# A change to a kernel

A Trainium2 kernel in raw Bass. Each change is traced through the code before it is run; then its result is given, and at the end why.

## The inputs

From the reference program:

~~~python
kernel_name = 'mk_adj_preln_d4_adj_r2_3ebd68'
~~~

The reference program's inputs, by name, type and shape:

~~~text
x: float32 [128, 64, 256]
adj: float32 [64, 64]
L0_gnn_Wq: float32 [256, 256]
L0_gnn_bq: float32 [256]
L0_gnn_Wk: float32 [256, 256]
L0_gnn_bk: float32 [256]
L0_gnn_Wv: float32 [256, 256]
L0_gnn_bv: float32 [256]
L0_gnn_Wo: float32 [256, 256]
L0_gnn_bo: float32 [256]
L1_gnn_w_qkv: float32 [256, 768]
L1_gnn_w_proj: float32 [256, 256]
L1_gnn_b_proj: float32 [256]
L1_gnn_ln_gamma: float32 [256]
L1_gnn_ln_beta: float32 [256]
L2_gnn_W: float32 [256, 256]
L2_gnn_a: float32 [512, 1]
L2_gnn_beta: float32 [1]
L3_gnn_w3_w: float32 [256, 512]
L3_gnn_w3_b: float32 [256]
L3_gnn_u3_w: float32 [256, 256]
L3_gnn_u3_b: float32 [256]
L3_gnn_w4_w: float32 [256, 512]
L3_gnn_w4_b: float32 [256]
L3_gnn_w5_w: float32 [256, 512]
L3_gnn_w5_b: float32 [256]
L3_gnn_u5_w: float32 [256, 256]
L3_gnn_u5_b: float32 [256]
~~~

## The kernel

This version passes the check below. Parts that the changes do not touch are left out, as marked.

~~~python
import concourse.bass as bass
from concourse import mybir
from contextlib import ExitStack
import numpy as np
F32 = mybir.dt.float32
F32R = mybir.dt.float32r
ALU = mybir.AluOpType
ACT = mybir.ActivationFunctionType
AX = mybir.AxisListType
B, N, D = 128, 64, 256
HEADS = 8
HD = D // HEADS
P = 128
EPS = 1e-5
ALPHA = 0.2
TILES = B * N // P
CT = 4
CW = CT * P
CHUNKS = TILES // CT
FT = D // P
# ... lines 21 to 23 left out
def wait(eng, sem, count):
    if not isinstance(count, int) or count > 0:
        eng.wait_ge(sem, count)
# ... lines 27 to 30 left out
def exists(chunk):
    return not isinstance(chunk, int) or 0 <= chunk < CHUNKS
# ... lines 33 to 43 left out
def f32(ap):
    return ap.bitcast(F32)
class Parts:
    def __init__(self, ctx, nc, name, shape):
        self.hi = ctx.enter_context(nc.sbuf_tensor(name + "_hi", shape, F32R))
        self.lo = ctx.enter_context(nc.sbuf_tensor(name + "_lo", shape, F32R))
# ... lines 50 to 54 left out
        last = pe.matmul(out, s, m, start=(begins and n == 0),
                         stop=(ends and n == len(terms) - 1))
# ... lines 57 to 63 left out
class LayerNorm:
    def __init__(self, nc, ctx, tag, x, ident, transposed=True):
        def sb(name, shape, dt=F32):
            return ctx.enter_context(nc.sbuf_tensor(f"{tag}_{name}", shape, dt))
        def sem(name):
            return ctx.semaphore(nc, f"{tag}_{name}")
        self.x, self.ident = x, ident
        self.stats = sb("stats", [P, CT, 6])
        self.mean_var = sb("mean_var", [P, CT, 2])
        self.var_eps = sb("var_eps", [P, CT])
        self.rstd = sb("rstd", [P, CT])
        self.minus_half = sb("minus_half", [P, CT])
        self.eps = sb("eps", [P, CT])
        self.carrier = sb("carrier", [P, 1])
# ... lines 78 to 80 left out
        self.bn_done = sem("bn_done")
        self.stats_ready = sem("stats_ready")
        self.half_ready = sem("half_ready")
        self.var_ready = sem("var_ready")
        self.rstd_ready = sem("rstd_ready")
        self.xn_ready = sem("xn_ready")
        self.xT_ready = sem("xT_ready")
        self.hT_hi_ready = sem("hT_hi_ready")
        self.hT_lo_ready = sem("hT_lo_ready")
    def dve_carry(self, dve, sem, count):
        dve.wait_ge(sem, count)
        dve.memset(self.carrier[:], 0.0)
    def dve_stats(self, dve, c):
        for t in range(CT):
            last = dve.bn_stats(self.stats[:, t, :], self.x[:, bass.ds(c * CT + t, 1), :])
        last.then_inc(self.bn_done, 1)
        self.dve_carry(dve, self.bn_done, c + 1)
        for t in range(CT):
            last = dve.bn_aggr(self.mean_var[:, t, :], self.stats[:, t, :])
        last.then_inc(self.stats_ready, 1)
    def pool_setup(self, pool):
        pool.memset(self.minus_half[:], -0.5).then_inc(self.half_ready, 1)
        pool.memset(self.eps[:], EPS).then_inc(self.half_ready, 1)
        pool.wait_ge(self.half_ready, 2)
    def pool_rstd(self, pool, c):
        pool.wait_ge(self.stats_ready, c + 1)
        pool.tensor_tensor(self.var_eps[:], self.mean_var[:, :, 1], self.eps[:], ALU.add)\
            .then_inc(self.var_ready, 1)
        pool.wait_ge(self.var_ready, c + 1)
        pool.tensor_tensor(self.rstd[:], self.var_eps[:], self.minus_half[:], ALU.pow)\
            .then_inc(self.rstd_ready, 1)
    def dve_normalise(self, dve, c):
        dve.wait_ge(self.rstd_ready, c + 1)
        wait(dve, self.xT_ready, c * FT)
        for t in range(CT):
            last = dve.tensor_scalar(self.xn[:, t:t + 1, :], self.x[:, bass.ds(c * CT + t, 1), :],
                                     self.mean_var[:, t, 0:1], self.rstd[:, t:t + 1],
                                     ALU.subtract, ALU.mult)
        last.then_inc(self.xn_ready, 1)
    def pe_transpose(self, pe, c, f, bank):
        pe.wait_ge(self.xn_ready, c + 1)
        for t in range(CT):
            last = pe.transpose(bank[:, t * P:(t + 1) * P], self.xn[:, t, f * P:(f + 1) * P], self.ident[:])
        last.then_inc(self.xT_ready, 1)
    def act_high(self, act, c, f, bank):
        act.wait_ge(self.xT_ready, c * FT + f + 1)
        act.activation(self.hT.hi[:, f, :], bank, ACT.Relu).then_inc(self.hT_hi_ready, 1)
    def dve_low(self, dve, c, f, bank):
        dve.wait_ge(self.hT_hi_ready, c * FT + f + 1)
        dve.scalar_tensor_tensor(self.hT.lo[:, f, :], bank, 0.0, f32(self.hT.hi[:, f, :]),
                                 ALU.max, ALU.subtract).then_inc(self.hT_lo_ready, 1)
def attention_phase(nc, tag, x, ident, psum, w, first_load=None, tail_norm=None):
    scores, ring = psum
# ... lines 134 to 136 left out
    with Phase(nc) as ctx:
        def sb(name, shape, dt=F32):
            return ctx.enter_context(nc.sbuf_tensor(f"{tag}_{name}", shape, dt))
        def sem(name):
            return ctx.semaphore(nc, f"{tag}_{name}")
        ln = LayerNorm(nc, ctx, tag, x, ident)
        hT = ln.hT
        names = ["q", "k", "v", "o"]
        parts = {n: Parts(ctx, nc, f"{tag}_w{n}", [P, FT, D]) for n in names}
# ... lines 146 to 151 left out
        qT = sb("qT", [P, FT, CW])
        kT = sb("kT", [P, FT, CW])
# ... lines 154 to 159 left out
        oT = Parts(ctx, nc, f"{tag}_oT", [P, FT, CW])
        if tail_norm:
# ... lines 162 to 168 left out
            beta = sb("beta", [P, D])
        w_loaded = [sem(f"w{n}_loaded") for n in names]
        small_loaded = sem("small_loaded")
# ... lines 172 to 193 left out
        x_done = sem("x_done")
        if tail_norm:
            o_bn = sem("o_bn")
            o_mv_ready = sem("o_mv_ready")
            o_var_ready = sem("o_var_ready")
            o_rstd_ready = sem("o_rstd_ready")
# ... lines 200 to 205 stand in the diff
        X_CUTS = [0, 1, 3, CHUNKS]
        small = [(adj2[0:N, :], w["adj"]), (adj2[N:P, :], w["adj"]), (out_bias[:], spread_rows(w["bo"], P))]
        if "bq" in w:
            small += [(col_bias[:, n, :], load_columns(w[b])) for n, b in enumerate(("bq", "bk", "bv"))]
        if tail_norm:
            small += [(gamma[:], spread_rows(tail_norm["gamma"], P)), (beta[:], spread_rows(tail_norm["beta"], P))]
# ... lines 212 to 219 left out
        with nc.Block() as block:
            @block.sync
            def _(sp):
# ... lines 223 to 227 left out
                for dst, src in small:
                    sp.dma_start(dst, src).then_inc(small_loaded, 16)
                sp.dma_start(stage[:, 3, :, :], w["wo"]).then_inc(w_loaded[3], 16)
                if first_load is not None:
                    for n in (1, 2):
                        a, b = X_CUTS[n] * CT, X_CUTS[n + 1] * CT
                        sp.dma_start(x[:, a:b, :], xs[:, a:b, :]).then_inc(x_loaded[n], 16)
# ... lines 235 to 244 stand in the diff
                    pool.tensor_tensor(sr, sr, mx[:, r, :].unsqueeze(2).to_broadcast([P, CT * 2, N]),
                                       ALU.subtract).then_inc(s_shifted, 1)
                def normalise(i, par, r):
                    pool.wait_ge(p_rtotal, i * R + r + 1)
                    sr = s[:, par, r, :, :, :].rearrange("p t m k -> p (t m) k")
                    pool.tensor_tensor(sr, sr, rtotal[:, r, :].unsqueeze(2).to_broadcast([P, CT * 2, N]),
                                       ALU.mult).then_inc(p_ready, 1)
                def body(i, par):
                    if isinstance(i, int) and i == -1:
                        ln.pool_rstd(pool, 0)
                        ln.pool_rstd(pool, 1)
# ... lines 256 to 259 left out
                        shift(i, par, 2)
                        shift(i, par, 3)
                    if tail_norm and exists(i - 3):
                        c = i - 3
                        pool.wait_ge(o_n_ready, c + 1)
# ... lines 265 to 270 stand in the diff
                        normalise(i, par, 0)
                    if tail_norm and exists(i - 2):
                        c = i - 2
                        pool.wait_ge(o_mv_ready, c + 1)
                        pool.tensor_tensor(o_var[:], o_mv[:, :, 1], ln.eps[:], ALU.add)\
                            .then_inc(o_var_ready, 1)
                        pool.wait_ge(o_var_ready, c + 1)
                        pool.tensor_tensor(o_rstd[:], o_var[:], ln.minus_half[:], ALU.pow)\
                            .then_inc(o_rstd_ready, 1)
                    if exists(i + 2):
                        ln.pool_rstd(pool, i + 2)
                    if exists(i):
                        normalise(i, par, 1)
                        normalise(i, par, 2)
                    if not tail_norm and exists(i - 1):
                        pool.wait_ge(ln.xn_ready, i)
                        xc = x[:, bass.ds((i - 1) * CT, CT), :]
                        pool.tensor_tensor(xc, xc, out_bias[:].unsqueeze(1).to_broadcast([P, CT, D]),
                                           ALU.add).then_inc(x_biased, 1)
                    if tail_norm and exists(i - 2):
                        xc = x[:, bass.ds((i - 2) * CT, CT), :]
                        pool.tensor_tensor(xc, xc, o[:], ALU.add).then_inc(x_plus_o, 1)
                    if exists(i):
                        normalise(i, par, 3)
                iterations(pool, body, 3 if tail_norm else 1)
            @block.scalar
            def _(act):
                for n in range(len(names)):
                    act.wait_ge(w_loaded[n], 16)
                    act.activation(parts[names[n]].hi[:], stage[:, n, :, :], ACT.Copy).then_inc(w_hi_ready, 1)
                if "bq" in w:
                    act.wait_ge(small_loaded, 16 * len(small))
                def exponential(i, par, r):
                    act.wait_ge(s_shifted, i * R + r + 1)
                    sr = s[:, par, r, :, :, :]
                    act.activation(sr, sr, ACT.Exp).then_inc(p_exp, 1)
                def copy_v(i, par, g):
                    act.wait_ge(v_ready, i * 2 + g + 1)
                    vb = ring[:, 2 + g, :].rearrange("p (t c) -> p t c", t=2)
                    for m in range(2):
                        for gr in range(2):
                            last = act.activation(
                                v[m * N:(m + 1) * N, par, 2 * g:2 * g + 2, gr, :],
                                vb[gr * N:(gr + 1) * N, :, m * P:(m + 1) * P], ACT.Copy)
                    last.then_inc(v_copied, 1)
                def body(i, par):
# ... lines 317 to 321 left out
                    if exists(i - 1):
                        for r in range(R):
                            act.wait_ge(pT_ready, (i - 1) * R + r + 1)
                            act.activation(pT[:, r, :, :].rearrange("p t q -> p (t q)"), ring[:, r, :],
                                           ACT.Copy).then_inc(pT_copied, 1)
                    if exists(i + 1):
                        for f in range(FT):
                            ln.act_high(act, i + 1, f, ring[:, f, :])
# ... lines 330 to 332 left out
                    if exists(i - 1):
                        for m in range(FT):
                            act.wait_ge(oT_ready, (i - 1) * FT + m + 1)
                            if "bq" in w:
                                ins = act.activation(oT.hi[:, m, :], ring[:, 2 + m, :], ACT.Identity,
                                                     bias=col_bias[:, 2, m:m + 1])
                            else:
                                ins = act.activation(oT.hi[:, m, :], ring[:, 2 + m, :], ACT.Copy)
                            ins.then_inc(oT_hi_ready, 1)
                    if exists(i + 1):
                        c = i + 1
                        for n, dst in enumerate((qT, kT)):
                            for m in range(FT):
                                act.wait_ge(qk_ready, c * 2 * FT + n * FT + m + 1)
                                if "bq" in w:
                                    ins = act.activation(dst[:, m, :], ring[:, 2 * n + m, :], ACT.Identity,
                                                         bias=col_bias[:, n, m:m + 1])
                                else:
                                    ins = act.activation(dst[:, m, :], ring[:, 2 * n + m, :], ACT.Copy)
# ... lines 352 to 354 left out
            def _(dve):
                def chunk_loaded(c):
                    if first_load is not None and isinstance(c, int) and c in X_CUTS:
                        dve.wait_ge(x_loaded[X_CUTS.index(c)], 16)
                chunk_loaded(0)
                ln.dve_stats(dve, 0)
                for n in range(len(names)):
                    dve.wait_ge(w_hi_ready, n + 1)
                    dve.tensor_tensor(parts[names[n]].lo[:], stage[:, n, :, :], f32(parts[names[n]].hi[:]),
                                      ALU.subtract).then_inc(w_lo_ready, 1)
                    if n == 0:
                        ln.dve_normalise(dve, 0)
                        dve.wait_ge(small_loaded, 16 * len(small))
                        if w["fill"] == "additive":
                            dve.tensor_scalar(mask1[:], adj2[:], -1.0, 1.0, ALU.mult, ALU.add)\
                                .then_inc(mask_steps, 1)
                            dve.wait_ge(mask_steps, 1)
                            dve.tensor_scalar(mask[:], mask1[:], -1e9, None, ALU.mult)\
                                .then_inc(mask_steps, 1)
                        else:
                            dve.tensor_scalar(mask[:], adj2[:], 0.0, MASKED, ALU.is_equal, ALU.mult)\
# ... lines 376 to 379 left out
                def mask_and_max(i, par, r):
                    dve.wait_ge(s_ready, i * R + r + 1)
                    dve.scalar_tensor_tensor(
                        sr(par, r), scores[:, r, :].rearrange("p (a k) -> p a k", k=N), SCALE,
                        mask[:].unsqueeze(1).to_broadcast([P, CT * 2, N]),
                        ALU.mult, ALU.add).then_inc(s_masked, 1)
# ... lines 386 to 392 left out
                def take_out(c, g):
                    dve.wait_ge(out_ready, c * 2 + g + 1)
                    ob = ring[:, g, :].rearrange("p (t c) -> p t c", t=2)
                    if tail_norm:
                        dve.tensor_tensor(o[:, 2 * g:2 * g + 2, :], ob,
                                          out_bias[:].unsqueeze(1).to_broadcast([P, 2, D]),
                                          ALU.add).then_inc(x_done, 1)
                    else:
                        xc = x[:, bass.ds(c * CT + 2 * g, 2), :]
                        dve.tensor_tensor(xc, xc, ob, ALU.add).then_inc(x_done, 1)
                def body(i, par):
# ... lines 404 to 412 left out
                    if exists(i - 2):
# ... lines 414 to 416 left out
                        else:
                            wait(dve, x_plus_o, c)
                            wait(dve, o_n_ready, c)
# ... lines 420 to 426 left out
                    if tail_norm and exists(i - 2):
                        c = i - 2
                        dve.wait_ge(x_done, c * 2 + 2)
# ... lines 430 to 447 left out
                    if exists(i - 1):
                        c = i - 1
                        for m in range(FT):
# ... lines 451 to 455 left out
                            else:
                                ins = dve.tensor_tensor(oT.lo[:, m, :], ring[:, 2 + m, :],
                                                        f32(oT.hi[:, m, :]), ALU.subtract)
# ... lines 459 to 462 left out
                    if tail_norm and exists(i - 3):
# ... lines 464 to 466 left out
                        xc = x[:, bass.ds(c * CT, CT), :]
                        dve.tensor_tensor(xc, xc, o_n[:], ALU.add).then_inc(x_final, 1)
                    if tail_norm and exists(i - 2):
                        c = i - 2
                        dve.wait_ge(o_rstd_ready, c + 1)
                        wait(dve, x_final, c)
                        for t in range(CT):
                            last = dve.tensor_scalar(o_n[:, t, :], o[:, t, :], o_mv[:, t, 0:1],
                                                     o_rstd[:, t:t + 1], ALU.subtract, ALU.mult)
                        last.then_inc(o_n_ready, 1)
                    if exists(i + 2):
                        ln.dve_normalise(dve, i + 2)
                iterations(dve, body, 3 if tail_norm else 2)
            @block.tensor
            def _(pe):
                def columns(parts_, m):
                    return [pair(parts_, slice(None), k, slice(m * P, (m + 1) * P)) for k in range(FT)]
                hT_moving = [pair(hT, slice(None), k, slice(None)) for k in range(FT)]
                def scores_of(i, r):
                    rows = slice(r * HD, (r + 1) * HD)
                    for t in range(CT):
                        for m in range(2):
                            for g in range(2):
                                tok = slice(t * P + g * N, t * P + (g + 1) * N)
# ... lines 491 to 494 left out
                def rows_product(stationary, weight, bank, g, signal):
                    for t in (2 * g, 2 * g + 1):
                        stat = [pair(stationary, slice(None), k, slice(t * P, (t + 1) * P)) for k in range(FT)]
                        mov = [pair(weight, slice(None), k, slice(None)) for k in range(FT)]
                        last = product(pe, ring[:, bank, (t % 2) * D:(t % 2 + 1) * D], stat, mov)
                    last.then_inc(signal, 1)
                def body(i, par):
# ... lines 502 to 506 left out
                    if exists(i):
                        pe.wait_ge(qk_copied, (i + 1) * 2 * FT)
                        wait(pe, s_masked, i * R)
# ... lines 510 to 512 left out
                    if exists(i):
                        scores_of(i, 1)
                        if isinstance(i, int) and i == 0:
                            pe.wait_ge(w_lo_ready, 4)
                        rows_product(hT, parts["v"], 2, 0, v_ready)
                        scores_of(i, 2)
                        rows_product(hT, parts["v"], 3, 1, v_ready)
                        scores_of(i, 3)
                    if exists(i - 1):
                        c = i - 1
                        for r in range(R):
                            if r < 2:
                                wait(pe, x_done, (i - 2) * 2 + r + 1)
# ... lines 526 to 528 left out
                            for t in range(CT):
                                last = pe.transpose(
                                    ring[:, r, t * P:(t + 1) * P],
                                    s[:, 1 - par, r, t, :, :].rearrange("p m k -> p (m k)"), ident[:])
                            last.then_inc(pT_ready, 1)
                    if exists(i + 1):
                        for f in range(FT):
                            if exists(i - 1):
                                pe.wait_ge(pT_copied, (i - 1) * R + f + 1)
                            ln.pe_transpose(pe, i + 1, f, ring[:, f, :])
                    if exists(i - 1):
                        c = i - 1
                        wait_apart(pe, pT_copied, i * R)
                        for m in range(FT):
                            rows = slice(m * N, (m + 1) * N)
                            for t in range(CT):
                                for g in range(2):
                                    for r in range(R):
                                        tok = slice(t * P + g * N, t * P + (g + 1) * N)
# ... lines 548 to 552 left out
                    if exists(i + 1):
                        c = i + 1
                        for n, name in enumerate(("q", "k")):
                            if isinstance(i, int) and i == -1:
                                pe.wait_ge(w_lo_ready, n + 1)
                            if n == 0:
                                pe.wait_ge(ln.hT_lo_ready, FT * (c + 1))
                            elif isinstance(i, int) and i == 0:
# ... lines 561 to 566 left out
                iterations(pe, body, 2)
def graph_attention_phase(nc, x, ident, psum, a, next_weights):
    wide, ring = psum
    WX = D + 2
    with Phase(nc) as ctx:
        def sb(name, shape, dt=F32):
# ... lines 573 to 580 stand in the diff
        a_rows = sb("a_rows", [P, 2, D])
        wa_terms = sb("wa_terms", [P, 2, FT, D])
        adj2 = sb("adj2", [P, N])
        beta = sb("beta", [P, 1])
        hw = sb("hw", [P, 2, CT, WX])
        e = sb("e", [P, CT, N])
        e_lrelu = sb("e_lrelu", [P, CT, N])
        mx = sb("mx", [P, CT])
        total = sb("total", [P, CT])
        rtotal = sb("rtotal", [P, CT])
# ... lines 591 to 598 stand in the diff
        w_hi_ready = sem("w_hi_ready")
        w_lo_ready = sem("w_lo_ready")
        att_cleared = sem("att_cleared")
        s2_ready = sem("s2_ready")
        hw_ready = sem("hw_ready")
        hw_copied = sem("hw_copied")
# ... lines 605 to 608 left out
        e_shifted = sem("e_shifted")
        e_exp = sem("e_exp")
        e_total = sem("e_total")
        e_rtotal = sem("e_rtotal")
        att_ready = sem("att_ready")
        attT_ready = sem("attT_ready")
# ... lines 615 to 624 stand in the diff
                body(i, i % 2)
            with eng.Fori(0, (CHUNKS - 3 - BEGIN) // 2) as j:
                body(j * 2 + BEGIN, 1)
                body(j * 2 + BEGIN + 1, 0)
            for i in range(CHUNKS - 3, CHUNKS + 1):
                body(i, i % 2)
        with nc.Block() as block:
            @block.sync
            def _(sp):
                sp.dma_start(w_ext[:, :, 0:D], a["L2_gnn_W"].rearrange("(k p) n -> p k n", p=P)).then_inc(w_loaded, 16)
                for n in range(2):
                    row = a["L2_gnn_a"][n * D:(n + 1) * D, :].rearrange("n a -> (n a)")
                    sp.dma_start(a_rows[:, n, :], spread_rows(row, P)).then_inc(small_loaded, 16)
                for g in range(2):
                    sp.dma_start(adj2[g * N:(g + 1) * N, :], a["adj"]).then_inc(small_loaded, 16)
                sp.dma_start(beta[:], spread_rows(a["L2_gnn_beta"], P)).then_inc(small_loaded, 16)
# ... lines 641 to 704 stand in the diff
                for n in range(2):
                    last = dve.tensor_tensor(wa_terms[:, n, :, :], w_ext[:, :, 0:D],
                                             a_rows[:, n, :].unsqueeze(1).to_broadcast([P, FT, D]), ALU.mult)
                last.then_inc(wa_steps, 1)
                dve.wait_ge(wa_steps, 1)
                for n in range(2):
                    last = dve.reduce_sum(w_ext[:, :, D + n], wa_terms[:, n, :, :], AX.X)
                last.then_inc(wa_steps, 1)
                dve.wait_ge(w_hi_ready, 1)
                dve.tensor_tensor(w.lo[:], w_ext[:], f32(w.hi[:]), ALU.subtract).then_inc(w_lo_ready, 1)
                dve.wait_ge(w_hi_ready, 2)
                dve.tensor_tensor(wa2.lo[:], w_ext[:, :, D + 1:D + 2].to_broadcast([P, FT, P]), f32(wa2.hi[:]),
# ... lines 717 to 730 stand in the diff
                        for g in range(2):
                            rows = slice(g * N, (g + 1) * N)
                            s2 = ring[rows, 2, :].rearrange("p (t g j) -> p t g j", g=2, j=N)[:, :, g, :]
                            last = dve.tensor_tensor(e[rows, :, :], s2,
                                                     hw[rows, par, :, D:D + 1].to_broadcast([N, CT, N]), ALU.add)
                        last.then_inc(e_sum, 1)
                        dve.wait_ge(e_sum, i + 1)
                        dve.scalar_tensor_tensor(e_lrelu[:], e[:], ALPHA, e[:], ALU.mult, ALU.max).then_inc(e_leaky, 1)
                        dve.wait_ge(e_leaky, i + 1)
                        dve.tensor_tensor(e[:], e_lrelu[:], adj2[:].unsqueeze(1).to_broadcast([P, CT, N]), ALU.mult)\
# ... lines 741 to 748 stand in the diff
                        dve.wait_ge(e_total, i + 1)
                        dve.reciprocal(rtotal[:], total[:]).then_inc(e_rtotal, 1)
                        dve.wait_ge(e_rtotal, i + 1)
                        wait(dve, attT_ready, i)
                        for g in range(2):
                            rows = slice(g * N, (g + 1) * N)
# ... lines 755 to 762 stand in the diff
                        dve.tensor_tensor(attT[:], ring[:, 3, :].rearrange("p (t q) -> p t q", q=P),
                                          beta_ident[:].unsqueeze(1).to_broadcast([P, CT, P]), ALU.add)\
# ... lines 765 to 789 stand in the diff
                        wait(pe, e_sum, c)
                        product(pe, ring[:, 2, :], [pair(wa2, slice(None), k, slice(None)) for k in range(FT)],
                                hT_moving).then_inc(s2_ready, 1)
                    if exists(i):
                        pe.wait_ge(att_ready, i + 1)
                        for t in range(CT):
                            last = pe.transpose(ring[:, 3, t * P:(t + 1) * P],
# ... lines 797 to 809 stand in the diff
                                last = pe.matmul(wide[:, 2 + g, (t % 2) * D:(t % 2 + 1) * D], attT[:, t, :],
                                                 hw[:, par, t, 0:D], start=True, stop=True)
                            last.then_inc(agg_ready, 1)
                iterations(pe, body)
class RecurrenceWeights:
# ... lines 815 to 830 left out
def recurrence_phase(nc, x, ident, psum, a, weights, out):
    bank_a, bank_b = psum
    ring, high = bank_b, bank_a
    GROUPS = CHUNKS // 2
    HALVES = 2 * STEPS
    with Phase(nc) as ctx:
        def sb(name, shape, dt=F32):
            return ctx.enter_context(nc.sbuf_tensor(f"l3_{name}", shape, dt))
        def sem(name):
            return ctx.semaphore(nc, f"l3_{name}")
        ln = LayerNorm(nc, ctx, "l3", x, ident, transposed=False)
        mats = ["w3", "w4", "w5", "u3", "u5"]
        wT = {m: Parts(ctx, nc, f"l3_{m}", [P, FT, D]) for m in mats}
        w_stage, u_stage, b_stage = weights.w, weights.u, weights.b
        bias = sb("bias", [P, 3, FT])
        adjT = sb("adjT", [P, P])
        adj = Parts(ctx, nc, "l3_adj", [P, P])
        h0 = [sb(f"h0_{q}", [P, FT, CW]) for q in "ab"]
        h = [sb(f"h_{q}", [P, FT, CW]) for q in "ab"]
        hp = [Parts(ctx, nc, f"l3_hp_{q}", [P, FT, CW]) for q in "ab"]
        tok = Parts(ctx, nc, "l3_tok", [P, CT, D])
        agg = Parts(ctx, nc, "l3_agg", [P, FT, CW])
        hu = sb("hu", [P, FT, CW])
        r = sb("r", [P, FT, CW])
        z = sb("z", [P, FT, CW])
        hv = sb("hv", [P, FT, CW])
        rh = sb("rh", [P, FT, CW])
        rhp = Parts(ctx, nc, "l3_rhp", [P, FT, CW])
# ... lines 859 to 871 left out
        agg_ready = sem("agg_ready")
# ... lines 873 to 893 left out
        x_done = sem("x_done")
        stored = sem("stored")
        class Half:
            def __init__(self, g, k):
                fixed = isinstance(g, int)
# ... lines 899 to 934 left out
        with nc.Block() as block:
            @block.sync
            def _(sp):
# ... lines 938 to 942 left out
                with sp.Fori(0, CHUNKS) as c:
                    sp.wait_ge(x_done, c * 2 + 2)
                    sp.dma_start(dst[:, bass.ds(c * CT, CT), :], x[:, bass.ds(c * CT, CT), :]).then_inc(stored, 16)
# ... lines 946 to 954 left out
            def _(act):
# ... lines 956 to 961 left out
                act.activation(adj.hi[:], adjT[:], ACT.Copy).then_inc(wT_hi_ready, 1)
                act.wait_ge(b_ready, 3)
                def enter(c, me):
                    for f in range(FT):
                        act.wait_ge(ln.xT_ready, c * FT + f + 1)
                        act.activation(hp[me].hi[:, f, :], ring[:, 2 + f, :], ACT.Relu)
                        act.activation(h0[me][:, f, :], ring[:, 2 + f, :], ACT.Relu).then_inc(h0_hi_ready, 1)
                def body(s):
# ... lines 970 to 981 left out
                    if not s.last:
                        act.wait_ge(hu_ready, n * FT + 1)
                        act.activation(hu[:, 0, :], ring[:, 2, :], ACT.Copy).then_inc(hu_copied, 1)
                    if not s.first:
                        act.wait_ge(rh_done, n)
                        act.activation(rhp.hi[:], rh[:], ACT.Copy).then_inc(rh_hi_ready, 1)
                    if not s.last:
                        act.wait_ge(hu_ready, (n + 1) * FT)
                        act.activation(hu[:, 1, :], ring[:, 3, :], ACT.Copy).then_inc(hu_copied, 1)
                        for m in range(FT):
                            act.wait_ge(agg_ready, n * FT + m + 1)
                            act.activation(agg.hi[:, m, :], high[:, m, :], ACT.Copy).then_inc(agg_hi_ready, 1)
# ... lines 994 to 1014 left out
            def _(dve):
# ... lines 1016 to 1021 left out
                for n, (wb, ub) in enumerate(((0, 3), (1, 3), (2, 4))):
                    dve.tensor_tensor(bias[:, n, :], b_stage[:, wb, :], b_stage[:, ub, :], ALU.add).then_inc(b_ready, 1)
                for n, m in enumerate(mats):
                    dve.wait_ge(wT_hi_ready, n + 1)
                    bank = ring[:, n, :] if n < 4 else high[:, 0, :]
                    dve.tensor_tensor(wT[m].lo[:], bank.rearrange("p (k o) -> p k o", k=FT), f32(wT[m].hi[:]),
                                      ALU.subtract).then_inc(wT_lo_ready, 1)
                dve.wait_ge(wT_hi_ready, 6)
                dve.tensor_tensor(adj.lo[:], adjT[:], f32(adj.hi[:]), ALU.subtract).then_inc(wT_lo_ready, 1)
# ... lines 1031 to 1036 left out
                def leave(c):
                    for q in range(2):
                        dve.wait_ge(final_ready, c * 2 + q + 1)
                        xc = x[:, bass.ds(c * CT + 2 * q, 2), :]
                        dve.tensor_tensor(xc, xc, ring[:, 2 + q, :].rearrange("p (t d) -> p t d", t=2),
                                          ALU.add).then_inc(x_done, 1)
                def body(s):
# ... lines 1044 to 1054 left out
                    if not s.first:
                        dve.wait_ge(r_done, n * FT)
                        dve.tensor_tensor(rh[:], r[:], old[:], ALU.mult).then_inc(rh_done, 1)
                        dve.wait_ge(rh_hi_ready, n)
                        dve.tensor_tensor(rhp.lo[:], rh[:], f32(rhp.hi[:]), ALU.subtract).then_inc(rh_lo_ready, 1)
                    if not s.last:
                        for m in range(FT):
                            dve.wait_ge(agg_hi_ready, n * FT + m + 1)
                            dve.tensor_tensor(agg.lo[:, m, :], high[:, m, :], f32(agg.hi[:, m, :]),
                                              ALU.subtract).then_inc(agg_lo_ready, 1)
# ... lines 1065 to 1070 left out
                    if not s.first:
                        dve.wait_ge(z_done, n * FT)
                        for m in range(FT):
# ... lines 1074 to 1077 left out
                            dve.tensor_tensor(hv[:, m, :], hv[:, m, :], z[:, m, :], ALU.mult).then_inc(hv_gated, 1)
                            dve.wait_ge(hv_gated, (n - 1) * FT + m + 1)
                            dve.tensor_tensor(new[:, m, :], old[:, m, :], hv[:, m, :], ALU.add).then_inc(h_done, 1)
                    if not s.last:
                        dve.wait_ge(hu_copied, (n + 1) * FT)
                        for m in range(FT):
                            dve.wait_ge(r_ready, n * FT + m + 1)
                            dve.tensor_tensor(r[:, m, :], ring[:, m, :], hu[:, m, :], ALU.add).then_inc(r_added, 1)
                    if s.enters is not None:
                        enter(s.enters, s.other)
                    if not s.first and s.before_step < STEPS - 1:
                        for m in range(FT):
                            dve.wait_ge(h_hi_ready, (s.before_later - 1) * FT + m + 1)
                            dve.tensor_tensor(hp[s.other].lo[:, m, :], h[s.other][:, m, :],
                                              f32(hp[s.other].hi[:, m, :]), ALU.subtract).then_inc(h_lo_ready, 1)
                    if s.k == 5 and s.enters is not None:
                        ln.dve_normalise(dve, s.chunk + 2)
                    if not s.last:
                        for m in range(FT):
                            dve.wait_ge(z_ready, n * FT + m + 1)
                            dve.tensor_tensor(z[:, m, :], high[:, m, :], hu[:, m, :], ALU.add).then_inc(z_added, 1)
# ... lines 1099 to 1105 left out
            def _(pe):
# ... lines 1107 to 1122 left out
                def body(s):
                    n = s.n
                    if not s.last:
# ... lines 1126 to 1142 left out
                        if s.left is not None:
                            pe.wait_ge(x_done, (s.left + 1) * 2)
# ... lines 1145 to 1153 left out
                        for m in range(FT):
# ... lines 1155 to 1158 left out
                            last.then_inc(agg_ready, 1)
# ... lines 1160 to 1177 left out
                    if s.leaves is not None:
# ... lines 1179 to 1183 left out
                        else:
                            pe.wait_ge(x_done, s.leaves * 2)
# ... lines 1186 to 1194 left out
def build(nc, a, out):
    with ExitStack() as ctx:
        x = ctx.enter_context(nc.sbuf_tensor("x", [P, TILES, D], F32))
        ident = ctx.enter_context(nc.sbuf_tensor("ident", [P, P], F32))
        scores = ctx.enter_context(nc.psum_tensor("scores", [P, 4, BANK], F32))
        ring = ctx.enter_context(nc.psum_tensor("ring", [P, 4, BANK], F32))
        ident_steps = ctx.enter_context(nc.semaphore("ident_steps"))
        ctx.enter_context(nc.allow_non_contiguous_dma(reason="small transposed and replicated loads"))
        with nc.Block() as block:
            @block.gpsimd
            def _(pool):
                pool.memset(ident[:], 0.0).then_inc(ident_steps, 1)
# ... lines 1207 to 1245 left out
~~~

## The check

Each version is built for the chip and then run in the instruction-level simulator with its race detector on. The run must end, and the outputs must be finite and agree with the reference within bounds. A version can fail by a data race, a semaphore race, a deadlock, NaN or inf, wrong values, a read of memory that it has not written, or a refusal by the build. The simulator fills memory that was never written with NaN and refuses most reads of bytes that still belong to an earlier tile.

## Change 1, to the kernel above

~~~diff
--- before.py
+++ after.py
@@ -200,6 +200,7 @@
             o_n_ready = sem("o_n_ready")
             o_scaled = sem("o_scaled")
             o_ln_ready = sem("o_ln_ready")
+            beta_less_one = sem("beta_less_one")
             x_plus_o = sem("x_plus_o")
             x_final = sem("x_final")
         x_loaded = [sem(f"x_loaded{n}") for n in range(3)] if first_load is not None else None
@@ -235,10 +236,9 @@
             @block.gpsimd
             def _(pool):
                 ln.pool_setup(pool)
+                pool.wait_ge(small_loaded, 16 * len(small))
                 if tail_norm:
-                    pool.wait_ge(small_loaded, 16 * len(small))
-                else:
-                    pool.wait_ge(small_loaded, 16 * len(small))
+                    pool.tensor_scalar(beta[:], beta[:], 1.0, -1.0, ALU.mult, ALU.add).then_inc(beta_less_one, 1)
                 def shift(i, par, r):
                     pool.wait_ge(s_max, i * R + r + 1)
                     sr = s[:, par, r, :, :, :].rearrange("p t m k -> p (t m) k")
@@ -265,6 +265,8 @@
                         pool.tensor_tensor(o_n[:], o_n[:], gamma[:].unsqueeze(1).to_broadcast([P, CT, D]),
                                            ALU.mult).then_inc(o_scaled, 1)
                         pool.wait_ge(o_scaled, c + 1)
+                        if isinstance(c, int) and c == 0:
+                            pool.wait_ge(beta_less_one, 1)
                         pool.tensor_tensor(o_n[:], o_n[:], beta[:].unsqueeze(1).to_broadcast([P, CT, D]),
                                            ALU.add).then_inc(o_ln_ready, 1)
                     if exists(i):
@@ -573,8 +575,17 @@
             return ctx.enter_context(nc.sbuf_tensor(f"l2_{name}", shape, dt))
         def sem(name):
             return ctx.semaphore(nc, f"l2_{name}")
-        ln = LayerNorm(nc, ctx, "l2", x, ident)
-        hT = ln.hT
+        stats = sb("stats", [P, CT, 6])
+        mean_var = sb("mean_var", [P, CT, 2])
+        var_eps = sb("var_eps", [P, CT])
+        minus_mean = sb("minus_mean", [P, CT])
+        rstd = sb("rstd", [P, 2, CT])
+        shift_by = sb("shift_by", [P, 2, CT])
+        minus_half = sb("minus_half", [P, CT])
+        eps = sb("eps", [P, CT])
+        carrier = sb("carrier", [P, 1])
+        hn = sb("hn", [P, CT, D])
+        hT = Parts(ctx, nc, "l2_hT", [P, FT, CW])
         w_ext = sb("w_ext", [P, FT, WX])
         w = Parts(ctx, nc, "l2_w", [P, FT, WX])
         wa2 = Parts(ctx, nc, "l2_wa2", [P, FT, P])
@@ -591,8 +602,7 @@
         att = sb("att", [P, CT, 2, N])
         attT = sb("attT", [P, CT, P])
         beta_ident = sb("beta_ident", [P, P])
-        y_neg = sb("y_neg", [P, CT, D])
-        y_pos = sb("y_pos", [P, CT, D])
+        y_exp = sb("y_exp", [P, CT, D])
         w_loaded = sem("w_loaded")
         small_loaded = sem("small_loaded")
         wa_steps = sem("wa_steps")
@@ -615,10 +625,18 @@
         attT_copied = sem("attT_copied")
         beta_ident_ready = sem("beta_ident_ready")
         agg_ready = sem("agg_ready")
-        y_read = sem("y_read")
         y_exp_ready = sem("y_exp_ready")
         x_plus_pos = sem("x_plus_pos")
         x_done = sem("x_done")
+        const_ready = sem("const_ready")
+        bn_done = sem("bn_done")
+        stats_ready = sem("stats_ready")
+        rstd_steps = sem("rstd_steps")
+        rstd_ready = sem("rstd_ready")
+        hn_ready = sem("hn_ready")
+        xT_ready = sem("xT_ready")
+        hT_hi_ready = sem("hT_hi_ready")
+        hT_lo_ready = sem("hT_lo_ready")
         BEGIN = 3
         def iterations(eng, body):
             for i in range(-1, BEGIN):
@@ -641,64 +659,80 @@
                 next_weights.load(sp)
             @block.gpsimd
             def _(pool):
-                ln.pool_setup(pool)
+                pool.memset(minus_half[:], -0.5).then_inc(const_ready, 1)
+                pool.memset(eps[:], EPS).then_inc(const_ready, 1)
                 pool.memset(att[:], 0.0).then_inc(att_cleared, 1)
-                pool.wait_ge(att_cleared, 1)
+                pool.wait_ge(const_ready, 2)
+                def norm(c, q):
+                    pool.wait_ge(stats_ready, c + 1)
+                    wait(pool, hn_ready, c - 1)
+                    pool.tensor_tensor(var_eps[:], mean_var[:, :, 1], eps[:], ALU.add).then_inc(rstd_steps, 1)
+                    pool.tensor_scalar(minus_mean[:], mean_var[:, :, 0], -1.0, 1.0, ALU.mult, ALU.mult)\
+                        .then_inc(rstd_steps, 1)
+                    pool.wait_ge(rstd_steps, c * 3 + 2)
+                    pool.tensor_tensor(rstd[:, q, :], var_eps[:], minus_half[:], ALU.pow).then_inc(rstd_steps, 1)
+                    pool.wait_ge(rstd_steps, c * 3 + 3)
+                    pool.tensor_tensor(shift_by[:, q, :], minus_mean[:], rstd[:, q, :], ALU.mult)\
+                        .then_inc(rstd_ready, 1)
                 def body(i, par):
-                    if isinstance(i, int) and i == -1:
-                        ln.pool_rstd(pool, 0)
-                        ln.pool_rstd(pool, 1)
-                        return
                     if exists(i):
                         pool.wait_ge(e_max, i + 1)
                         pool.tensor_tensor(e[:], e[:], mx[:].unsqueeze(2).to_broadcast([P, CT, N]),
                                            ALU.subtract).then_inc(e_shifted, 1)
-                    if exists(i + 2):
-                        ln.pool_rstd(pool, i + 2)
-                    if exists(i - 1):
-                        c = i - 1
-                        pool.wait_ge(y_read, (c + 1) * 2)
-                        xc = x[:, bass.ds(c * CT, CT), :]
-                        pool.tensor_tensor(xc, xc, y_pos[:], ALU.add).then_inc(x_plus_pos, 1)
+                    if exists(i + 3):
+                        norm(i + 3, 1 - par)
+                norm(0, 0)
+                norm(1, 1)
                 iterations(pool, body)
             @block.scalar
             def _(act):
+                def normalise(c, q):
+                    act.wait_ge(rstd_ready, c + 1)
+                    wait(act, xT_ready, c * FT)
+                    for t in range(CT):
+                        last = act.activation(hn[:, t:t + 1, :], x[:, bass.ds(c * CT + t, 1), :], ACT.Relu,
+                                              bias=shift_by[:, q, t:t + 1], scale=rstd[:, q, t:t + 1])
+                    last.then_inc(hn_ready, 1)
+                normalise(0, 0)
                 act.wait_ge(wa_steps, 2)
                 act.activation(w.hi[:], w_ext[:], ACT.Copy).then_inc(w_hi_ready, 1)
                 act.activation(wa2.hi[:], w_ext[:, :, D + 1:D + 2].to_broadcast([P, FT, P]), ACT.Copy)\
                     .then_inc(w_hi_ready, 1)
-                def copy_hw(i, par, t):
-                    act.wait_ge(hw_ready, i * CT + t + 1)
-                    act.activation(hw[:, par, t, :], wide[:, t, 0:WX], ACT.Copy).then_inc(hw_copied, 1)
                 def body(i, par):
                     if exists(i + 1):
                         for f in range(FT):
-                            ln.act_high(act, i + 1, f, ring[:, f, :])
+                            act.wait_ge(xT_ready, (i + 1) * FT + f + 1)
+                            act.activation(hT.hi[:, f, :], ring[:, f, :], ACT.Copy).then_inc(hT_hi_ready, 1)
                     if exists(i - 1):
                         c = i - 1
                         wait(act, x_done, c)
                         for g in range(2):
                             act.wait_ge(agg_ready, c * 2 + g + 1)
                             y = wide[:, 2 + g, 0:2 * D].rearrange("p (t c) -> p t c", t=2)
-                            tiles = slice(2 * g, 2 * g + 2)
-                            act.activation(y_pos[:, tiles, :], y, ACT.Relu)
-                            act.activation(y_neg[:, tiles, :], y, ACT.Relu, scale=-1.0).then_inc(y_read, 1)
-                        act.wait_ge(y_read, (c + 1) * 2)
-                        act.activation(y_neg[:], y_neg[:], ACT.Exp, scale=-1.0).then_inc(y_exp_ready, 1)
-                    if exists(i + 1):
-                        for t in (0, 1):
-                            copy_hw(i + 1, 1 - par, t)
+                            act.activation(y_exp[:, 2 * g:2 * g + 2, :], y, ACT.Exp).then_inc(y_exp_ready, 1)
                     if exists(i):
                         act.wait_ge(e_shifted, i + 1)
                         act.activation(e[:], e[:], ACT.Exp).then_inc(e_exp, 1)
+                    if exists(i + 2):
+                        normalise(i + 2, par)
                     if exists(i + 1):
-                        for t in (2, 3):
-                            copy_hw(i + 1, 1 - par, t)
+                        for t in range(CT):
+                            act.wait_ge(hw_ready, (i + 1) * CT + t + 1)
+                            act.activation(hw[:, 1 - par, t, :], wide[:, t, 0:WX], ACT.Copy).then_inc(hw_copied, 1)
                 iterations(act, body)
             @block.vector
             def _(dve):
-                ln.dve_stats(dve, 0)
-                ln.dve_normalise(dve, 0)
+                def x_stats(c):
+                    wait(dve, rstd_ready, c)
+                    for t in range(CT):
+                        last = dve.bn_stats(stats[:, t, :], x[:, bass.ds(c * CT + t, 1), :])
+                    last.then_inc(bn_done, 1)
+                    dve.wait_ge(bn_done, c + 1)
+                    dve.memset(carrier[:], 0.0)
+                    for t in range(CT):
+                        last = dve.bn_aggr(mean_var[:, t, :], stats[:, t, :])
+                    last.then_inc(stats_ready, 1)
+                x_stats(0)
                 dve.wait_ge(att_cleared, 1)
                 dve.wait_ge(w_loaded, 16)
                 dve.wait_ge(small_loaded, 16 * 5)
@@ -717,14 +751,8 @@
                                   ALU.subtract).then_inc(w_lo_ready, 1)
                 dve.tensor_scalar(beta_ident[:], ident[:], beta[:, 0:1], None, ALU.mult).then_inc(beta_ident_ready, 1)
                 dve.wait_ge(beta_ident_ready, 1)
+                x_stats(1)
                 def body(i, par):
-                    if exists(i + 1):
-                        for f in range(FT):
-                            ln.dve_low(dve, i + 1, f, ring[:, f, :])
-                    if isinstance(i, int) and i == -1:
-                        ln.dve_stats(dve, 1)
-                        ln.dve_normalise(dve, 1)
-                        return
                     if exists(i):
                         dve.wait_ge(s2_ready, i + 1)
                         dve.wait_ge(hw_copied, (i + 1) * CT)
@@ -741,8 +769,18 @@
                             .then_inc(e_masked, 1)
                         dve.wait_ge(e_masked, i + 1)
                         dve.reduce_max(mx[:], e[:], AX.X).then_inc(e_max, 1)
-                    if exists(i + 2):
-                        ln.dve_stats(dve, i + 2)
+                    if exists(i + 1):
+                        for f in range(FT):
+                            dve.wait_ge(hT_hi_ready, (i + 1) * FT + f + 1)
+                            dve.tensor_tensor(hT.lo[:, f, :], ring[:, f, :], f32(hT.hi[:, f, :]),
+                                              ALU.subtract).then_inc(hT_lo_ready, 1)
+                    if exists(i - 1):
+                        c = i - 1
+                        for g in range(2):
+                            dve.wait_ge(agg_ready, c * 2 + g + 1)
+                            y = wide[:, 2 + g, 0:2 * D].rearrange("p (t c) -> p t c", t=2)
+                            xc = x[:, bass.ds(c * CT + 2 * g, 2), :]
+                            dve.scalar_tensor_tensor(xc, y, 0.0, xc, ALU.max, ALU.add).then_inc(x_plus_pos, 1)
                     if exists(i):
                         dve.wait_ge(e_exp, i + 1)
                         dve.reduce_sum(total[:], e[:], AX.X).then_inc(e_total, 1)
@@ -755,8 +793,8 @@
                             last = dve.tensor_tensor(att[rows, :, g, :], e[rows, :, :],
                                                      rtotal[rows, :].unsqueeze(2).to_broadcast([N, CT, N]), ALU.mult)
                         last.then_inc(att_ready, 1)
-                    if exists(i + 2):
-                        ln.dve_normalise(dve, i + 2)
+                    if exists(i + 3):
+                        x_stats(i + 3)
                     if exists(i):
                         wait(dve, agg_ready, i * 2)
                         dve.wait_ge(attT_ready, i + 1)
@@ -765,25 +803,31 @@
                             .then_inc(attT_copied, 1)
                     if exists(i - 1):
                         c = i - 1
-                        dve.wait_ge(y_exp_ready, c + 1)
-                        dve.wait_ge(x_plus_pos, c + 1)
+                        dve.wait_ge(y_exp_ready, (c + 1) * 2)
+                        dve.wait_ge(x_plus_pos, (c + 1) * 2)
                         xc = x[:, bass.ds(c * CT, CT), :]
-                        dve.scalar_tensor_tensor(xc, y_neg[:], -1.0, xc, ALU.add, ALU.add).then_inc(x_done, 1)
+                        dve.scalar_tensor_tensor(xc, y_exp[:], 1.0, xc, ALU.min, ALU.add).then_inc(x_done, 1)
                 iterations(dve, body)
             @block.tensor
             def _(pe):
                 hT_moving = [pair(hT, slice(None), k, slice(None)) for k in range(FT)]
-                for f in range(FT):
-                    ln.pe_transpose(pe, 0, f, ring[:, f, :])
+                def transpose_x(c):
+                    pe.wait_ge(hn_ready, c + 1)
+                    for f in range(FT):
+                        for t in range(CT):
+                            last = pe.transpose(ring[:, f, t * P:(t + 1) * P], hn[:, t, f * P:(f + 1) * P], ident[:])
+                        last.then_inc(xT_ready, 1)
+                transpose_x(0)
                 def body(i, par):
                     if exists(i + 1):
                         c = i + 1
                         if isinstance(i, int) and i == -1:
                             pe.wait_ge(w_lo_ready, 2)
-                        pe.wait_ge(ln.hT_lo_ready, (c + 1) * FT)
+                        pe.wait_ge(hT_lo_ready, (c + 1) * FT)
                         for t in range(CT):
                             if exists(i - 1) and t >= 2:
-                                pe.wait_ge(y_read, (i - 1) * 2 + t - 1)
+                                pe.wait_ge(y_exp_ready, (i - 1) * 2 + t - 1)
+                                pe.wait_ge(x_plus_pos, (i - 1) * 2 + t - 1)
                             stat = [pair(hT, slice(None), k, slice(t * P, (t + 1) * P)) for k in range(FT)]
                             mov = [pair(w, slice(None), k, slice(None)) for k in range(FT)]
                             product(pe, wide[:, t, 0:WX], stat, mov).then_inc(hw_ready, 1)
@@ -797,13 +841,13 @@
                                                 att[:, t, :, :].rearrange("p g j -> p (g j)"), ident[:])
                         last.then_inc(attT_ready, 1)
                     if exists(i + 2):
-                        for f in range(FT):
-                            ln.pe_transpose(pe, i + 2, f, ring[:, f, :])
+                        transpose_x(i + 2)
                     if exists(i):
                         if exists(i + 1):
                             pe.wait_ge(hw_copied, (i + 2) * CT)
                         else:
-                            pe.wait_ge(y_read, i * 2)
+                            pe.wait_ge(y_exp_ready, i * 2)
+                            pe.wait_ge(x_plus_pos, i * 2)
                         pe.wait_ge(attT_copied, i + 1)
                         for g in range(2):
                             for t in (2 * g, 2 * g + 1):
~~~

### Trace

1. The hunks, in order.
- Attention, semaphores: adds `beta_less_one`.
- Attention, Pool prologue: one `small_loaded` wait on both paths; with `tail_norm`, `beta` becomes beta − 1 in place.
- Attention, Pool body: a wait on `beta_less_one` when `c` is the integer 0.
- Graph buffers: the `LayerNorm` object is replaced by local tiles; `rstd` and `shift_by` have two slots; `hn` and `hT` are local; `y_exp` replaces `y_neg` and `y_pos`.
- Graph semaphores: drops `y_read`, adds nine.
- Graph Pool: `norm(c, q)`; the y_pos addition is gone.
- Graph ScalarE: `normalise`, Exp of `wide` banks 2 and 3, hw copies moved last.
- Graph VectorE: `x_stats`, low parts after `e_max`, ReLU addition directly from `wide`, final `min`/`add`.
- Graph TensorE: `transpose_x`, and `y_exp_ready` with `x_plus_pos` in place of `y_read`.

2. Beta. The `small_loaded` total covers the beta DMA before the in-place write. Does the c = 0 wait exist if i = 3 is symbolic? The attention `iterations` is left out. If that wait is skipped, Pool has meanwhile run pairs such as `pool.wait_ge(self.var_ready, c + 1)`, whose increment comes from a later Pool instruction. The Trainium skill says each Q7 core takes the next instruction only after its share of the last, so completion of the later one covers beta. Closed.

3. Arithmetic. ELU is max(y,0) + min(exp y,1) − 1. The new graph code adds the first two terms, and the −1 arrives through beta in o_n, added by `xc, xc, o_n[:]`. LayerNorm ignores a constant shift, and the graph phase's result has its −1 restored. Whether the `tail_norm` phase is the one just before the graph phase is in left-out lines of `build`; nothing printed contradicts it. Normalising as Relu(rstd·x − mean·rstd) equals the old ReLU after transpose. `minus_mean` is mean·(−1)·1. Values agree.

4. Slots of `norm`. CHUNKS = 16. Prologue: (0,0), (1,1). i = −1 has par 1, so norm(2,0) and `normalise(i + 2, par)` = (1,1). i = 0: norm(3,1), normalise(2,0). i = 3: norm(6,0), normalise(5,1). i = 12: norm(15,1). i = 13: exists(16) is false. Slots agree. norm(c) overwrites the slot of c−2 after `wait(pool, hn_ready, c - 1)`, which means normalise(c−2) is complete.

5. Single-slot tiles. Can x_stats(c) overwrite `mean_var` while Pool reads it? `wait(dve, rstd_ready, c)` means norm(c−1) ended. `minus_mean` is written after stats_ready ≥ c+1, itself behind rstd_ready ≥ c. `rstd_steps` is 3c+2 after the two independent operations and 3c+3 after pow. For c = 2 these are 8 and 9. All Pool reads after writes have waits. bn_stats to bn_aggr keeps `bn_done` and the carrier memset.

6. `hn`, `ring` 0/1 and `hT`. normalise(c) waits xT_ready ≥ 2c, the transposes of c−1. transpose_x(i+2) follows the TensorE wait hT_lo_ready ≥ 2(i+2), so both readers of chunk i+1 have left ring 0 and 1. hT.hi(c) waits for xT_ready(c), issued after hw and s2 of c−1, and matmuls complete in order. The low part waits for the high part, so those bank reads are serial. Closed.

7. Startup. VectorE x_stats(0) feeds norm(0), then ScalarE normalise(0), then TensorE transposes. `wa_steps` comes from VectorE after DMA and `att_cleared`; w_hi follows normalise(0); x_stats(1) needs rstd_ready ≥ 1. The removed Pool wait on `att_cleared` leaves VectorE's own wait, and Pool never touches `att` again. No cycle.

8. Middle trip i = 4. VectorE e_sum(4) uses s2 and hw copies from trip 3, so e_max, then lo(5). TensorE hw(5) needs lo(5) and, for t = 2, y_exp_ready ≥ 7 and x_plus_pos ≥ 7; both engines give 7 from agg(3) group 0. t = 3 needs 8. ScalarE Exp(3) needs x_done ≥ 3 from trip 3. Pool shifts e(4), ScalarE exponentiates, VectorE makes att(4), TensorE transposes it, then transpose_x(6) needs hn_ready ≥ 7 from normalise(6). agg(4) needs hw_copied ≥ 24, the last ScalarE item. x_stats(7) needs rstd_ready ≥ 7, from norm(6) in the previous trip. No cycle.

9. Early and last trips of `wide`. Could hw(1) overwrite uncopied hw(0)? TensorE waits hT_lo_ready ≥ 4; VectorE's lo(1) follows `dve.wait_ge(hw_copied, (i + 1) * CT)` = 4. Closed. i = 15: agg waits y_exp_ready ≥ 30 and x_plus_pos ≥ 30, both readers of agg(14). Closed. hw slot 1−par is rewritten after ScalarE waited for agg(i−1).

10. The two new readers of `wide` 2+g. ScalarE: `act.wait_ge(agg_ready, c * 2 + g + 1)`, then `act.activation(y_exp[...], y, ACT.Exp)`. VectorE: `dve.wait_ge(agg_ready, c * 2 + g + 1)`, then `dve.scalar_tensor_tensor(xc, y, 0.0, xc, ALU.max, ALU.add)`. Does anything order them? Take c = 3, g = 0: both wait for agg_ready ≥ 7. VectorE has also waited for hT_hi_ready ≥ 12, which precedes Exp on ScalarE, so it orders only the earlier hi copy. ScalarE waits x_done ≥ 3, an earlier chunk. `x_plus_pos` is waited on by TensorE and the later VectorE addition, never by ScalarE; `y_exp_ready` is waited on by VectorE only after both reads. Both read 512 fp32 columns, all partitions, of the same bank.

11. Does read against read matter? The Trainium skill's PSUM page says ScalarE-read with VectorE-read on one bank and quadrant raises `PSUM_COLLISION` and returns wrong data, and that the hardware does not arbitrate. The bytes themselves have no writer in between, so a byte-only detector would stay silent. The old code had ScalarE alone read these banks, with `y_read`. VectorE reaches its read just after the low parts, while ScalarE reaches Exp just after the high parts, so overlap is plausible on most chunks.

12. Remaining operands. The VectorE ReLU addition has one PSUM input and one SBUF input, legal. The final addition waits for y_exp_ready and x_plus_pos ≥ 2(c+1), and ScalarE rewrites y_exp only after x_done ≥ c. Scale and bias are [P,1] fp32 tiles. Pool operands are all in SBUF. Exp of moderate y stays finite. Space shrinks by roughly one 4 KiB tile.

13. Weighing. Semaphore counts, slots, values and progress all close. The one open place is the pair of unordered reads of `wide[:, 2 + g]` by ScalarE and VectorE, a bank conflict under the skill's rule on reads. It stays possible that the check ignores read pairs, in which case the version would pass. The forecast is a bank conflict in the first trip with i − 1 = 0.

Verdict before the run: it fails with a data race (chance of passing: 48 in 100).

### Result

The version failed with a data race.

~~~text
PsumBankConflict: PSUM bank conflict (core 0): DVE READ(scores) and the earlier Activation READ(scores) both use PSUM bank 2, partitions 0-31, and nothing orders them: the earlier instruction is Activation instruction #806 and engine DVE is only synchronized with Activation instructions through #805.
Prior Instruction I-7297 : ACT Activation wait:S[l2_agg_ready]>=1 out=[dt.float32@l2_y_exp_set:[[1024, 128], [1, 512]]] in=[dt.float32@scores_set+1024:[[2048, 128], [1, 512]], 0, 1, 0] func=ActivationFunctionType.Exp  update:S[l2_y_exp_ready]++1
Current Instruction I-7671 : DVE TensorScalarPtr wait:S[l2_agg_ready]>=1 out=[dt.float32@x_set:[[16384, 128], [1, 512]]] in=[dt.float32@scores_set+1024:[[2048, 128], [1, 512]], 0, dt.float32@x_set:[[16384, 128], [1, 512]]] op0=AluOpType.max reverse0=False op1=AluOpType.add reverse1=False apply_transpose=False is_tensor_scalar_addr=False is_scalar_tensor_tensor=True is_tensor_tensor_scan=False negate_second_output=False  update:S[l2_x_plus_pos]++1
~~~

## Trying a fix

Step 10 found this fault. The message's bank 2 of `scores` is `wide[:, 2]` at g = 0, c = 0: Activation #806 is the Exp, and the VectorE addition is synchronized only through #805. VectorE must wait for the matching `y_exp_ready` count; this covers g = 1 too.

~~~diff
--- before.py
+++ after.py
@@ -779,4 +779,5 @@
                         for g in range(2):
                             dve.wait_ge(agg_ready, c * 2 + g + 1)
+                            dve.wait_ge(y_exp_ready, c * 2 + g + 1)
                             y = wide[:, 2 + g, 0:2 * D].rearrange("p (t c) -> p t c", t=2)
                             xc = x[:, bass.ds(c * CT + 2 * g, 2), :]
~~~

Exp of group g is the increment number 2c + g + 1 of `y_exp_ready`, so each bank is read by one engine after the other. Before that Exp, ScalarE needs only the high parts, `agg_ready` and `x_done` of the chunk before, none of which waits for this addition, so no cycle arises. Later ScalarE copies of banks 2 and 3 follow TensorE's `x_plus_pos` wait. A fault in a later phase could still be hidden. Chance of passing: 88 in 100.

The patched version passed the check.

The run confirms that a VectorE wait for the Exp of the same group removes the conflict; the patched version was not run on a chip. The patch cures the fault and keeps all of the change. It gives up VectorE reading a bank of group g ahead of that group's Exp, while Exp of g = 1 may still overlap the VectorE read for g = 0. The printed code shows no other place to mend.

## Why change 1 failed

The deciding rule is that two engines may not access one bank and quadrant at once, reads against reads included. It comes from the PSUM page of the Trainium skill. Before the change ScalarE alone read these banks, so its own queue kept the reads apart. That page reports error status 1004 and mostly wrong data for colliding readers, so on a chip the fault would be met whenever the reads overlap (not run).

The trace in hindsight. The forecast was right. Step 10 decided it, and step 11 supplied the read-against-read rule. The result settles the doubt in step 13 that the check might ignore read pairs. Step 2 could not see the left-out attention `iterations` but closed the case with the wait skipped as well; step 3 leaned on left-out lines of `build` for which phase precedes the graph phase. The trace named no second fault, and the patched version showed none.

To carry over. When a change lets a second engine read or write a PSUM bank in a quadrant that another engine also uses, look for waits that order the two accesses, directly or through a chain over other engines; a shared wait on the producer orders neither against the other, and the skill's bank rule covers read pairs.
